# A change to a kernel

A Trainium2 kernel in Tile for eight cores. Each change is traced through the code before it is run; then its result is given, and at the end why.

## The inputs

From the reference program:

~~~python
kernel_name = 'mk_xattn_seq_d2_seqx_r8_d16588'
~~~

The reference program's inputs, by name, type and shape, before any split over the cores:

~~~text
x: bfloat16 [8, 100, 128]
ctx_1024: bfloat16 [8, 1444, 128]
L0_xattn_wq: bfloat16 [128, 1024]
L0_xattn_wk: bfloat16 [128, 1024]
L0_xattn_wv: bfloat16 [128, 1024]
L0_xattn_wo: bfloat16 [1024, 128]
L0_xattn_norm_w: bfloat16 [128]
~~~

## The kernel

This version passes the check below.

~~~python
from concourse import bass, mybir
from concourse.masks import make_identity
BF = mybir.dt.bfloat16
F32 = mybir.dt.float32
ALU = mybir.AluOpType
ACT = mybir.ActivationFunctionType
AX = mybir.AxisListType
ET = mybir.EngineType
NQ, D, NH = 100, 128, 16
NKV = 1444
NT = 12
KT = [122, 122] + [120] * 10
OFF = [sum(KT[:t]) for t in range(NT)]
KW = [128 if t % 4 < 3 and t != 1 or t == NT - 1 else KT[t] for t in range(NT)]
GROUPS = [(0, 4), (4, 4), (8, 4), (12, 4)]
LAST = len(GROUPS) - 1
DIRECT = 10
SHIFT2 = 30.0
def input_shard_spec():
    b = ("core_a", "core_b", "hbm")
    return {
        "x": (b, None, None), "ctx_1024": (b, None, None), "L0_xattn_wv": (None, b), "L0_xattn_wo": (b, None),
    }
def kernel(tc, ins, outs):
    with tc.manual_schedule(engines={ET.PE, ET.Activation, ET.DVE, ET.SP, ET.Pool}):
        body(tc, ins, outs)
def body(tc, ins, outs):
    nc = tc.nc
    x, ctx = ins["x"], ins["ctx_1024"]
    wq, wk, wv, wo = (ins["L0_xattn_" + k] for k in ("wq", "wk", "wv", "wo"))
    nw = ins["L0_xattn_norm_w"]
    out = outs[0]
    v, s, g, pe, sy = nc.vector, nc.scalar, nc.gpsimd, nc.tensor, nc.sync
    with tc.sbuf_pool(name="sb", bufs=1) as sb, tc.sbuf_pool(name="pp", bufs=20) as pp, tc.sbuf_pool(
        name="pl", bufs=2
    ) as pl, tc.psum_pool(name="ps", bufs=4) as ps, tc.psum_pool(name="pc", bufs=2) as pc, tc.psum_pool(
        name="pm", bufs=2
    ) as pm:
        x_sb = sb.tile([NQ, D], BF, name="x_sb")
        nw_sb = sb.tile([D, 1], BF, name="nw_sb")
        wq_sb = sb.tile([D, 256], BF, name="wq_sb")
        wk_sb = sb.tile([D, 256], BF, name="wk_sb")
        wq_my = sb.tile([D, 128], BF, name="wq_my")
        wk_my = sb.tile([D, 128], BF, name="wk_my")
        wv_sb = sb.tile([D, 128], BF, name="wv_sb")
        wo_bd = sb.tile([128, 2, D], BF, name="wo_bd")
        cn = sb.tile([122, NT, D], BF, name="cn")
        ca = sb.tile([122, NT, 132], BF, name="ca")
        c_main = ctx[0, 0:1440, :].rearrange("(p t) d -> p t d", t=NT)
        c_rest = ctx[0, 1440:1444, :].rearrange("(p t) d -> p t d", t=2)
        sy.dma_start(out=x_sb[:], in_=x[0, :, :])
        g.dma_start(out=nw_sb[:], in_=nw[:].unsqueeze(1))
        sy.dma_start(out=wq_sb[:], in_=wq[:, 0:256])
        sy.dma_start(out=wk_sb[:], in_=wk[:, 0:256])
        sy.dma_start(out=cn[0:120, 0:4, :], in_=c_main[:, 0:4, :])
        sy.dma_start(out=cn[120:122, 0:2, :], in_=c_rest)
        pid = sy.partition_id()
        sy.dma_start(out=wq_my[:], in_=wq[:, bass.ds(pid * 128, 128)])
        sy.dma_start(out=wk_my[:], in_=wk[:, bass.ds(pid * 128, 128)])
        sy.dma_start(out=cn[0:120, 4:NT, :], in_=c_main[:, 4:NT, :])
        sy.dma_start(out=wv_sb[:], in_=wv[:, :])
        ones = sb.tile([128, 128], BF, name="ones")
        v.memset(ones[:], 1.0)
        ident = sb.tile([128, 128], BF, name="ident")
        make_identity(nc, ident[:])
        g.memset(wo_bd[:], 0.0)
        sy.dma_start(out=wo_bd[0:64, 0, :], in_=wo[0:64, :])
        sy.dma_start(out=wo_bd[64:128, 1, :], in_=wo[64:128, :])
        eps = sb.tile([128, 1], F32, name="eps")
        v.memset(eps[:], 1e-6)
        tiny = sb.tile([128, 2], F32, name="tiny")
        s.preload_act_table_set("natural_log_exp_and_others")
        wkT_bd = sb.tile([128, 2, D], BF, name="wkT_bd")
        g.memset(wkT_bd[:], 0.0)
        qT = sb.tile([128, 2, 2, NQ], BF, name="qT")
        v.memset(qT[:], 0.0)
        cT = sb.tile([D, NKV + 8], BF, name="cT")
        v.memset(cT[:, NKV : NKV + 8], 0.0)
        v.memset(ca[:, :, D : D + 1], 1.0)
        rl_all = sb.tile([128, 17], F32, name="rl_all")
        v.memset(rl_all[:], 1.0)
        mine = sb.tile([NQ, D], BF, name="mine")
        identf = sb.tile([128, 128], F32, name="identf")
        g.tensor_copy(identf[:], ident[:])
        def warm(n, w=128):
            d = pc.tile([128, 512], F32, name="c")
            for _ in range(n):
                pe.matmul(d[:, 0:w], lhsT=ones[:, 0:128], rhs=ones[:, 0:w], start=True, stop=True)
        def warm2(n):
            d = pc.tile([128, 512], F32, name="c")
            for _ in range(n):
                pe.matmul(d[:, 0:128], lhsT=ones[:, 0:128], rhs=ones[:, 0:128], start=True, stop=True)
        wqT = sb.tile([128, D], BF, name="wqT")
        wvT = sb.tile([128, D], BF, name="wvT")
        wkT = sb.tile([128, 2, D], BF, name="wkT")
        m_my = sb.tile([128, 2 * D], BF, name="m_my")
        m_all = sb.tile([128, 8, 2 * D], BF, name="m_all")
        o_my = sb.tile([128, 2 * D], BF, name="o_my")
        o_all = sb.tile([128, 8, 2 * D], BF, name="o_all")
        def share(dst, src):
            with tc.collective(replica_groups=[list(range(8))], shared_outs=[dst[:]], sems=1) as cc:
                (recv,) = cc.sems
                cc.remote_dma_broadcast_einops(dst[:], src[:], remote_sem=recv, repeat="R p f -> S p R f")
                cc.wait_inc(recv, 16, acquire=[dst[:]])
        def transpose(pool, tag, src, evacs, k=128):
            t_ps = pool.tile([128, 1024], BF, name=tag)
            pe.transpose(t_ps[:, 0:k], src, ident[0:k, 0:k])
            for f in evacs:
                f(t_ps)
        xsq = sb.tile([NQ, D], F32, name="xsq")
        st = sb.tile([NQ, 4], F32, name="st")
        dg = sb.tile([NQ, NQ], F32, name="dg")
        onesf = sb.tile([NQ, 128], F32, name="onesf")
        g.memset(onesf[:], 1.0)
        rb = sb.tile([128, 1, NQ], F32, name="rb")
        xT = sb.tile([D, NQ], BF, name="xT")
        xnT = sb.tile([D, NQ], BF, name="xnT")
        qk = sb.tile([D, NH * NQ], BF, name="qk")
        ctp = {}
        def ctx_evac(b, eng):
            o, w = OFF[b * 4], sum(KT[b * 4 : b * 4 + 4])
            eng(cT[:, o : o + w], ctp[b][:, 0:w])
        def ctx_transpose(b, eng):
            t_ps = pm.tile([128, 1024], BF, name="m")
            o = OFF[b * 4]
            for t in range(b * 4, b * 4 + 4):
                k = KT[t]
                pe.transpose(t_ps[:, OFF[t] - o : OFF[t] - o + k], cn[0:k, t, :], ident[0:k, 0:k])
            ctp[b] = t_ps
            if eng:
                ctx_evac(b, eng)
        qkp = {}
        def qk_evac(p0, n, eng):
            eng(qk[:, p0 * NQ : (p0 + n) * NQ], qkp[p0][:, 0 : n * NQ])
        def qk_proj(p0, n):
            qkp[p0] = k_ps = pm.tile([128, 512], F32, name="m")
            for h in range(p0, p0 + n):
                pe.matmul(
                    k_ps[:, (h - p0) * NQ : (h - p0 + 1) * NQ], lhsT=m_all[:, h // 2, (h % 2) * D : (h % 2 + 1) * D],
                    rhs=xnT[:], start=True, stop=True,
                )
        vcopy, scopy = v.tensor_copy, s.copy
        warm(16)
        transpose(pm, "m", x_sb[:], [lambda p: v.tensor_scalar(xT[:], p[:, 0:NQ], nw_sb[:], None, op0=ALU.mult)], NQ)
        s.activation(xsq[:], x_sb[:], ACT.Square, accum_out=st[:, 0:1])
        s.activation(st[:, 1:2], st[:, 0:1], ACT.Ln, bias=eps[0:NQ], scale=1.0 / D)
        s.activation(st[:, 2:3], st[:, 1:2], ACT.Exp, scale=-0.5)
        v.tensor_scalar(dg[:], identf[0:NQ, 0:NQ], st[:, 2:3], None, op0=ALU.mult)
        warm(5)
        for par, ev in ((1, scopy), (0, vcopy)):
            q_ps = ps.tile([128, 512], F32, name="s")
            for j in range(2):
                pe.matmul(
                    q_ps[:, j * NQ : (j + 1) * NQ], lhsT=wq_sb[:, j * D : (j + 1) * D], rhs=xT[:],
                    start=True, stop=True,
                )
            r = slice(par * 64, par * 64 + 64)
            ev(qT[r, :, par, :], q_ps[r, 0 : 2 * NQ].rearrange("p (j q) -> p j q", j=2))
        t_ps = pm.tile([128, 1024], BF, name="m")
        for j in range(2):
            pe.transpose(t_ps[:, j * D : (j + 1) * D], wk_sb[:, j * D : (j + 1) * D], ident[:])
        s.copy(wkT[:], t_ps[:, 0 : 2 * D].rearrange("p (j d) -> p j d", j=2))
        r_ps = ps.tile([128, 512], F32, name="s")
        pe.matmul(r_ps[:, 0:NQ], lhsT=onesf[:], rhs=dg[:], start=True, stop=True)
        v.tensor_copy(rb[:, 0, :], r_ps[:, 0:NQ])
        warm(0)
        c_ps = pm.tile([128, 1024], BF, name="m")
        def c_part(t0, eng):
            for t in (t0, t0 + 1):
                pe.transpose(c_ps[:, OFF[t] : OFF[t] + KT[t]], cn[0 : KT[t], t, :], ident[0 : KT[t], 0 : KT[t]])
            o, w = OFF[t0], KT[t0] + KT[t0 + 1]
            eng(cT[:, o : o + w], c_ps[:, o : o + w])
        k_ps = [ps.tile([128, 512], F32, name="s"), pc.tile([128, 512], F32, name="c")]
        for j in range(2):
            pe.matmul(
                k_ps[j][:, 0:200], lhsT=wkT[:, j, :], rhs=qT[:, j, :, :].rearrange("p t q -> p (t q)"),
                start=True, stop=True,
            )
            v.tensor_tensor(
                qk[:, j * 200 : (j + 1) * 200].rearrange("p (t q) -> p t q", t=2),
                k_ps[j][:, 0:200].rearrange("p (t q) -> p t q", t=2), rb[:].to_broadcast([128, 2, NQ]), op=ALU.mult,
            )
        c_part(0, scopy)
        g.tensor_tensor(xnT[:], xT[:], rb[:, 0, :], op=ALU.mult)
        warm(3)
        def m_a():
            transpose(pm, "m", wq_my[:], [lambda p: v.tensor_copy(wqT[:], p[:, 0:128])])
        def m_b():
            transpose(pm, "m", wk_my[:], [
                lambda p: v.tensor_copy(wkT_bd[0:64, 0, :], p[0:64, 0:128]),
                lambda p: v.tensor_copy(wkT_bd[64:128, 1, :], p[64:128, 0:128]),
            ])
        def m_c():
            o_ps = pm.tile([128, 512], F32, name="m")
            pe.matmul(
                o_ps[:, 0:256], lhsT=wqT[:], rhs=wkT_bd[:].rearrange("p t d -> p (t d)"), start=True, stop=True
            )
            v.tensor_copy(m_my[:], o_ps[:, 0:256])
            share(m_all, m_my)
        sy.dma_start(out=ca[0:120, :, 0:D], in_=c_main)
        sy.dma_start(out=ca[120:122, 0:2, 0:D], in_=c_rest)
        def wvo_a():
            transpose(pm, "m", wv_sb[:], [lambda p: v.tensor_copy(wvT[:], p[:, 0:128])])
        def wvo_b():
            o_ps = pm.tile([128, 512], F32, name="m")
            pe.matmul(
                o_ps[:, 0:256], lhsT=wvT[:], rhs=wo_bd[:].rearrange("p t d -> p (t d)"), start=True, stop=True
            )
            v.tensor_copy(o_my[:], o_ps[:, 0:256])
            share(o_all, o_my)
        def wvo(h):
            return o_all[:, h // 2, (h % 2) * D : (h % 2 + 1) * D]
        CT = sb.tile([D, NH * NQ], BF, name="CT")
        xa = sb.tile([NQ, D], F32, name="xa")
        steps = [(gi, t) for gi in range(len(GROUPS)) for t in range(NT)]
        acc, pts, lss, aps = {}, {}, {}, {}
        def score_first():
            w, k = KW[0], KT[0]
            pts[0] = pt = pp.tile([128, 400], BF, name="pt")
            for a in (0, 200):
                sp = ps.tile([128, 512], F32, name="s")
                pe.matmul(sp[0:w, 0:200], lhsT=cT[:, 0:w], rhs=qk[:, a : a + 200], start=True, stop=True)
                s.activation(pt[0:k, a : a + 200], sp[0:k, 0:200], ACT.Exp)
        def score(i):
            if i == 0:
                return score_first()
            gi, t = steps[i]
            q0, n, k = GROUPS[gi][0] * NQ, GROUPS[gi][1] * NQ, KT[t]
            sp = ps.tile([128, 512], F32, name="s")
            w = KW[t]
            pe.matmul(sp[0:w, 0:n], lhsT=cT[:, OFF[t] : OFF[t] + w], rhs=qk[:, q0 : q0 + n], start=True, stop=True)
            pt = pp.tile([128, 400], BF, name="pt")
            s.activation(pt[0:k, 0:n], sp[0:k, 0:n], ACT.Exp)
            pts[i] = pt
        def add(i):
            gi, t = steps[i]
            n, k = GROUPS[gi][1] * NQ, KT[t]
            if gi == LAST and t >= DIRECT:
                return
            eng = v if t % 3 else g
            if t < 3:
                lss[gi, t] = pts[i]
            else:
                ls = lss[gi, t % 3]
                eng.tensor_tensor(ls[0:k, 0:n], ls[0:k, 0:n], pts[i][0:k, 0:n], op=ALU.add)
        def merge(gi, j):
            n, k = GROUPS[gi][1] * NQ, KT[j]
            a, b = lss[gi, 1], lss[gi, j]
            v.tensor_tensor(a[0:k, 0:n], a[0:k, 0:n], b[0:k, 0:n], op=ALU.add)
        def pv(i):
            gi, t = steps[i]
            n, k = GROUPS[gi][1] * NQ, KT[t]
            if t == 0:
                acc[gi] = pc.tile([128, 512], F32, name="c")
            pe.matmul(
                acc[gi][:, 0:n], lhsT=cn[0:k, t, :], rhs=pts[i][0:k, 0:n], start=(t == 0), stop=(t == NT - 1)
            )
        def evac(gi):
            p0, nh = GROUPS[gi]
            v.tensor_copy(CT[:, p0 * NQ : (p0 + nh) * NQ], acc[gi][:, 0 : nh * NQ])
        def l_mm(l_ps, src, k, nh, first, last):
            n = nh * NQ
            for h in range(nh):
                w = min(128, n - h * NQ)
                pe.matmul(
                    l_ps[0:w, h : h + 1], lhsT=src[0:k, h * NQ : h * NQ + w], rhs=ones[0:k, 0:1],
                    start=(first and h == 0), stop=last, skip_group_check=True,
                )
        def sums(gi):
            aps[gi, "l"] = l_ps = pm.tile([128, 512], F32, name="m")
            l_mm(l_ps, lss[gi, 1], 122, GROUPS[gi][1], True, True)
        def recip(gi):
            p0, nh = GROUPS[gi]
            v.reciprocal(rl_all[0:NQ, p0 : p0 + nh], aps[gi, "l"][0:NQ, 0:nh])
        def a_mm(gi):
            p0, nh = GROUPS[gi]
            aps[gi] = pm.tile([128, 512], F32, name="m")
            for h in range(nh):
                pe.matmul(
                    aps[gi][0:NQ, h * D : (h + 1) * D], lhsT=CT[:, (p0 + h) * NQ : (p0 + h + 1) * NQ],
                    rhs=wvo(p0 + h), start=True, stop=True,
                )
        def a_add(gi, h):
            p = GROUPS[gi][0] + h
            v.scalar_tensor_tensor(
                xa[:], aps[gi][0:NQ, h * D : (h + 1) * D], rl_all[0:NQ, p : p + 1], xa[:] if p else x_sb[:],
                op0=ALU.mult, op1=ALU.add,
            )
        LAG = 3
        todo = {
            0: [lambda: c_part(2, vcopy)],
            1: [m_a, lambda: ctx_transpose(1, vcopy)],
            2: [m_b],
            3: [m_c],
            5: [lambda: ctx_transpose(2, vcopy)],
            6: [wvo_a],
            7: [wvo_b],
        }
        for gi in range(1, len(GROUPS)):
            e = gi * NT - (4 if gi > 1 else 3)
            todo.setdefault(e, []).append(lambda gi=gi: qk_proj(*GROUPS[gi]))
            todo.setdefault(e + 1, []).append(lambda gi=gi: qk_evac(*GROUPS[gi], scopy))
        def later(i, f, *a):
            todo.setdefault(i, []).append(lambda: f(*a))
        for gi in range(LAST):
            e = (gi + 1) * NT
            a = e + 6
            later(e + 1, merge, gi, 2)
            later(e + 2, merge, gi, 0)
            for d, f in ((e + 3, evac), (e + 5, sums), (e + 6, recip), (a, a_mm)):
                later(d, f, gi)
            for h in range(GROUPS[gi][1]):
                later(a + 1 + h, a_add, gi, h)
        n_steps = len(steps)
        first_adds = {i: [] for i in range(8)}
        first_adds.update({8: range(0, 5), 9: (5, 6), 10: (7, 8, 9), 11: (10,), 12: (11,)})
        for i in range(n_steps):
            score(i)
            for j in first_adds.get(i, [i - 1]):
                add(j)
            if i >= LAG:
                pv(i - LAG)
            for f in todo.get(i, []):
                f()
        p0, nh = GROUPS[LAST]
        l_ps = pm.tile([128, 512], F32, name="m")
        a3, a2, a1 = range(n_steps - 3, n_steps)
        def l_acc(j):
            l_mm(l_ps, lss[LAST, j], KT[j], nh, j == 1, False)
        def l_pt(i):
            l_mm(l_ps, pts[i], KT[steps[i][1]], nh, False, i == a1)
        pv(a3)
        l_acc(1)
        pv(a2)
        l_acc(2)
        l_acc(0)
        pv(a1)
        l_pt(a2)
        l_pt(a1)
        warm2(4)
        c0 = p0 * NQ
        s.copy(CT[:, c0 : c0 + NQ], acc[LAST][:, 0:NQ])
        s.copy(CT[:, c0 + NQ : c0 + nh * NQ], acc[LAST][:, NQ : nh * NQ])
        a_ps = [ps.tile([128, 512], F32, name="s") for _ in range(nh)]
        for h in range(nh):
            pe.matmul(
                a_ps[h][0:NQ, 0:D], lhsT=CT[:, c0 + h * NQ : c0 + (h + 1) * NQ], rhs=wvo(p0 + h), start=True, stop=True
            )
        rl = rl_all[0:NQ, p0 : p0 + nh]
        v.reciprocal(rl, l_ps[0:NQ, 0:nh])
        xp_ps = pm.tile([128, 512], F32, name="m")
        pe.matmul(xp_ps[:, 0:NQ], lhsT=xa[:], rhs=identf[0:NQ, 0:NQ], start=True, stop=False)
        warm2(5)
        a_sb = sb.tile([NQ, nh, D], BF, name="a_sb")
        for h in range(nh):
            if h % 2:
                s.mul(a_sb[:, h, :], a_ps[h][0:NQ, 0:D], rl[:, h : h + 1])
            else:
                v.tensor_scalar(a_sb[:, h, :], a_ps[h][0:NQ, 0:D], rl[:, h : h + 1], None, op0=ALU.mult)
            pe.matmul(xp_ps[:, 0:NQ], lhsT=a_sb[:, h, :], rhs=ident[0:NQ, 0:NQ], start=False, stop=(h == nh - 1))
        warm2(6)
        xpT = sb.tile([D, NQ], BF, name="xpT")
        s.copy(xpT[:], xp_ps[:, 0:NQ])
        blocks = [(0, 2), (2, 6), (6, 10), (10, 12)]
        s2 = [ps.tile([128, 512], F32, name="s") for _ in blocks]
        for sp, (t0, t1) in zip(s2, blocks):
            for t in range(t0, t1):
                pe.matmul(
                    sp[:, (t - t0) * NQ : (t - t0 + 1) * NQ], lhsT=cT[:, OFF[t] : OFF[t] + 128], rhs=xpT[:],
                    start=True, stop=True,
                )
        for h in range(nh):
            v.scalar_tensor_tensor(
                xa[:], a_ps[h][0:NQ, 0:D], rl[:, h : h + 1], xa[:], op0=ALU.mult, op1=ALU.add
            )
        p2 = sb.tile([122, NT, NQ], BF, name="p2")
        for sp, (t0, t1) in zip(s2, blocks):
            s.activation(
                p2[:, t0:t1, :], sp[0:122, 0 : (t1 - t0) * NQ].rearrange("p (t q) -> p t q", q=NQ), ACT.Exp,
                bias=-SHIFT2,
            )
        c2 = pc.tile([128, 512], F32, name="c")
        for t in range(NT):
            k = KT[t]
            pe.matmul(c2[0:NQ, 0:129], lhsT=p2[0:k, t, :], rhs=ca[0:k, t, 0:129], start=(t == 0), stop=(t == NT - 1))
        rl2 = rl_all[0:NQ, NH : NH + 1]
        v.reciprocal(rl2, c2[0:NQ, 128:129])
        v.scalar_tensor_tensor(mine[:], c2[0:NQ, 0:D], rl2, xa[:], op0=ALU.mult, op1=ALU.add)
        okt = sb.tile([128, 2, NH + 1], F32, name="okt")
        cnt = sb.tile([128, 1], BF, name="cnt")
        fl = sb.tile([1, 1], F32, name="fl")
        v.tensor_scalar(okt[:, 0, :], rl_all[:], 1e-30, None, op0=ALU.is_gt)
        v.scalar_tensor_tensor(
            okt[:, 1, :], rl_all[:], 1e26, okt[:, 0, :], op0=ALU.is_lt, op1=ALU.mult, accum_out=cnt[:]
        )
        f_ps = pm.tile([128, 512], F32, name="m")
        pe.matmul(f_ps[0:1, 0:1], lhsT=cnt[:], rhs=ones[:, 0:1], start=True, stop=True)
        v.tensor_scalar(fl[:], f_ps[0:1, 0:1], 128.0 * (NH + 1) - 0.5, None, op0=ALU.is_gt)
        H = NQ // 2
        every = sb.tile([H, 8, 2 * D], BF, name="every")
        fe = sb.tile([1, 8, 1], F32, name="fe")
        ov = out[:, :, :].rearrange("r (p t) d -> p r (t d)", t=2)
        parts = [(0, 26), (26, H)]
        with tc.collective(replica_groups=[list(range(8))], shared_outs=[every[:], fe[:]], sems=3) as cc:
            for (a, b), sem in zip(parts, cc.sems):
                cc.remote_dma_broadcast_einops(
                    every[a:b], mine[2 * a : 2 * b, :], remote_sem=sem, repeat="R (p t) f -> S p R (t f)", sizes={"t": 2}
                )
            cc.remote_dma_broadcast_einops(fe[:], fl[:], remote_sem=cc.sems[2], repeat="R p f -> S p R f")
            for (a, b), sem in zip(parts, cc.sems):
                cc.wait_inc(sem, 16, acquire=[every[a:b]])
            cc.wait_inc(cc.sems[2], 16, acquire=[fe[:]])
        for a, b in parts:
            sy.dma_start(out=ov[a:b], in_=every[a:b])
        fs = sb.tile([1, 1], F32, name="fs")
        fi = sb.tile([1, 1], mybir.dt.int32, name="fi")
        v.tensor_reduce(fs[:], fe[:, :, 0], axis=AX.X, op=ALU.add)
        v.tensor_scalar(fi[:], fs[:], 7.5, None, op0=ALU.is_lt)
        bad = nc.values_load(fi[0:1, 0:1], min_val=0, max_val=1)
        def row_softmax(lhs, m, dst):
            sp = [ps.tile([128, 512], F32, name="s") for _ in range(3)]
            w = [sum(KT[b * 4 : b * 4 + 4]) for b in range(3)]
            mx = fbp.tile([128, 8], F32, name="mx")
            p = fbp.tile([128, NKV], BF, name="p")
            pT = fbp.tile([122, NT, 128], BF, name="pT")
            for b in range(3):
                o = OFF[b * 4]
                pe.matmul(sp[b][0:m, 0 : w[b]], lhsT=lhs, rhs=cT[:, o : o + w[b]], start=True, stop=True)
                v.tensor_reduce(mx[0:m, b : b + 1], sp[b][0:m, 0 : w[b]], axis=AX.X, op=ALU.max)
            v.tensor_reduce(mx[0:m, 3:4], mx[0:m, 0:3], axis=AX.X, op=ALU.max)
            v.tensor_scalar(mx[0:m, 3:4], mx[0:m, 3:4], -1.0, None, op0=ALU.mult)
            for b in range(3):
                o = OFF[b * 4]
                s.activation(
                    p[0:m, o : o + w[b]], sp[b][0:m, 0 : w[b]], ACT.Exp, bias=mx[0:m, 3:4],
                    accum_out=mx[0:m, 4 + b : 5 + b],
                )
            v.tensor_reduce(mx[0:m, 7:8], mx[0:m, 4:7], axis=AX.X, op=ALU.add)
            v.reciprocal(mx[0:m, 7:8], mx[0:m, 7:8])
            for b in range(3):
                tp = pm.tile([128, 1024], BF, name="m")
                for t in range(b * 4, b * 4 + 4):
                    o = (t % 4) * 128
                    pe.transpose(tp[0 : KT[t], o : o + m], p[0:m, OFF[t] : OFF[t] + KT[t]], ident[0:m, 0:m])
                for t in range(b * 4, b * 4 + 4):
                    o = (t % 4) * 128
                    v.tensor_copy(pT[0 : KT[t], t, 0:m], tp[0 : KT[t], o : o + m])
            c = pc.tile([128, 512], F32, name="c")
            for t in range(NT):
                k = KT[t]
                pe.matmul(c[0:m, 0:D], lhsT=pT[0:k, t, 0:m], rhs=cn[0:k, t, :], start=(t == 0), stop=(t == NT - 1))
            v.tensor_scalar(dst, c[0:m, 0:D], mx[0:m, 7:8], None, op0=ALU.mult)
        with tc.If(bad != 0):
            with tc.sbuf_pool(name="fb", bufs=2) as fbp:
                with tc.For_i(0, NH * NQ, NQ) as q0:
                    lq = fbp.tile([D, NQ], BF, name="lq")
                    v.tensor_copy(lq[:], qk[:, bass.ds(q0, NQ)])
                    cf = fbp.tile([NQ, D], BF, name="cf")
                    row_softmax(lq[:], NQ, cf[:])
                    tp = pm.tile([128, 1024], BF, name="m")
                    pe.transpose(tp[:, 0:NQ], cf[:], ident[0:NQ, 0:NQ])
                    v.tensor_copy(CT[:, bass.ds(q0, NQ)], tp[:, 0:NQ])
                aT2 = ps.tile([128, 512], F32, name="s")
                a2 = ps.tile([128, 512], F32, name="s")
                for p in range(NH):
                    cq = CT[:, p * NQ : (p + 1) * NQ]
                    pe.matmul(aT2[:, 0:NQ], lhsT=wvo(p), rhs=cq, start=(p == 0), stop=False)
                    pe.matmul(a2[0:NQ, 0:D], lhsT=cq, rhs=wvo(p), start=(p == 0), stop=(p == NH - 1))
                pe.matmul(aT2[:, 0:NQ], lhsT=x_sb[:], rhs=ident[0:NQ, 0:NQ], start=False, stop=True)
                xpT2 = fbp.tile([D, NQ], BF, name="xpT2")
                v.tensor_copy(xpT2[:], aT2[:, 0:NQ])
                xa2 = fbp.tile([NQ, D], F32, name="xa2")
                v.tensor_tensor(xa2[:], a2[0:NQ, 0:D], x_sb[:], op=ALU.add)
                c2f = fbp.tile([NQ, D], F32, name="c2f")
                row_softmax(xpT2[:], NQ, c2f[:])
                fin = fbp.tile([128, D], BF, name="fin")
                v.memset(fin[:], 0.0)
                v.tensor_tensor(fin[0:NQ, :], c2f[:], xa2[:], op=ALU.add)
                ev2 = fbp.tile([128, 8, D], BF, name="ev2")
                with tc.collective(replica_groups=[list(range(8))], shared_outs=[ev2[:]], sems=1) as cc:
                    (recv,) = cc.sems
                    cc.remote_dma_broadcast_einops(ev2[:], fin[:], remote_sem=recv, repeat="R p f -> S p R f")
                    cc.wait_inc(recv, 16, acquire=[ev2[:]])
                sy.dma_start(out=out[:, :, :].rearrange("r q d -> q r d"), in_=ev2[0:NQ, :, :])
~~~

## The check

Each version is built for the chip and then run in the instruction-level simulator with its race detector on. The run must end, and the outputs must be finite and agree with the reference within bounds. A version can fail by a data race, a semaphore race, a deadlock, NaN or inf, wrong values, a read of memory that it has not written, or a refusal by the build. The simulator fills memory that was never written with NaN and refuses most reads of bytes that still belong to an earlier tile. Tile gives a tile its slot at its first write; tiles of one tag take their slots in the order in which the code first writes them, while other ready work may be reordered; a deadlock over slots is found when the kernel is built.

## Change 1, to the kernel above

~~~diff
--- before.py
+++ after.py
@@ -12,7 +12,7 @@
 KT = [122, 122] + [120] * 10
 OFF = [sum(KT[:t]) for t in range(NT)]
 KW = [128 if t % 4 < 3 and t != 1 or t == NT - 1 else KT[t] for t in range(NT)]
-GROUPS = [(0, 4), (4, 4), (8, 4), (12, 4)]
+GROUPS = [(0, 4), (4, 5), (9, 4), (13, 3)]
 LAST = len(GROUPS) - 1
 DIRECT = 10
 SHIFT2 = 30.0
@@ -43,7 +43,7 @@
         wq_my = sb.tile([D, 128], BF, name="wq_my")
         wk_my = sb.tile([D, 128], BF, name="wk_my")
         wv_sb = sb.tile([D, 128], BF, name="wv_sb")
-        wo_bd = sb.tile([128, 2, D], BF, name="wo_bd")
+        wo_sb = sb.tile([128, D], BF, name="wo_sb")
         cn = sb.tile([122, NT, D], BF, name="cn")
         ca = sb.tile([122, NT, 132], BF, name="ca")
         c_main = ctx[0, 0:1440, :].rearrange("(p t) d -> p t d", t=NT)
@@ -59,21 +59,16 @@
         sy.dma_start(out=wk_my[:], in_=wk[:, bass.ds(pid * 128, 128)])
         sy.dma_start(out=cn[0:120, 4:NT, :], in_=c_main[:, 4:NT, :])
         sy.dma_start(out=wv_sb[:], in_=wv[:, :])
+        sy.dma_start(out=wo_sb[:], in_=wo[:, :])
         ones = sb.tile([128, 128], BF, name="ones")
         v.memset(ones[:], 1.0)
         ident = sb.tile([128, 128], BF, name="ident")
         make_identity(nc, ident[:])
-        g.memset(wo_bd[:], 0.0)
-        sy.dma_start(out=wo_bd[0:64, 0, :], in_=wo[0:64, :])
-        sy.dma_start(out=wo_bd[64:128, 1, :], in_=wo[64:128, :])
         eps = sb.tile([128, 1], F32, name="eps")
         v.memset(eps[:], 1e-6)
         tiny = sb.tile([128, 2], F32, name="tiny")
         s.preload_act_table_set("natural_log_exp_and_others")
-        wkT_bd = sb.tile([128, 2, D], BF, name="wkT_bd")
-        g.memset(wkT_bd[:], 0.0)
-        qT = sb.tile([128, 2, 2, NQ], BF, name="qT")
-        v.memset(qT[:], 0.0)
+        qT = sb.tile([128, 2, NQ], BF, name="qT")
         cT = sb.tile([D, NKV + 8], BF, name="cT")
         v.memset(cT[:, NKV : NKV + 8], 0.0)
         v.memset(ca[:, :, D : D + 1], 1.0)
@@ -93,6 +88,7 @@
         wqT = sb.tile([128, D], BF, name="wqT")
         wvT = sb.tile([128, D], BF, name="wvT")
         wkT = sb.tile([128, 2, D], BF, name="wkT")
+        wkT_my = sb.tile([128, D], BF, name="wkT_my")
         m_my = sb.tile([128, 2 * D], BF, name="m_my")
         m_all = sb.tile([128, 8, 2 * D], BF, name="m_all")
         o_my = sb.tile([128, 2 * D], BF, name="o_my")
@@ -147,19 +143,14 @@
         s.activation(st[:, 2:3], st[:, 1:2], ACT.Exp, scale=-0.5)
         v.tensor_scalar(dg[:], identf[0:NQ, 0:NQ], st[:, 2:3], None, op0=ALU.mult)
         warm(5)
-        for par, ev in ((1, scopy), (0, vcopy)):
-            q_ps = ps.tile([128, 512], F32, name="s")
-            for j in range(2):
-                pe.matmul(
-                    q_ps[:, j * NQ : (j + 1) * NQ], lhsT=wq_sb[:, j * D : (j + 1) * D], rhs=xT[:],
-                    start=True, stop=True,
-                )
-            r = slice(par * 64, par * 64 + 64)
-            ev(qT[r, :, par, :], q_ps[r, 0 : 2 * NQ].rearrange("p (j q) -> p j q", j=2))
         t_ps = pm.tile([128, 1024], BF, name="m")
         for j in range(2):
             pe.transpose(t_ps[:, j * D : (j + 1) * D], wk_sb[:, j * D : (j + 1) * D], ident[:])
         s.copy(wkT[:], t_ps[:, 0 : 2 * D].rearrange("p (j d) -> p j d", j=2))
+        for j, ev in ((0, vcopy), (1, scopy)):
+            q_ps = ps.tile([128, 512], F32, name="s")
+            pe.matmul(q_ps[:, 0:NQ], lhsT=wq_sb[:, j * D : (j + 1) * D], rhs=xT[:], start=True, stop=True)
+            ev(qT[:, j, :], q_ps[:, 0:NQ])
         r_ps = ps.tile([128, 512], F32, name="s")
         pe.matmul(r_ps[:, 0:NQ], lhsT=onesf[:], rhs=dg[:], start=True, stop=True)
         v.tensor_copy(rb[:, 0, :], r_ps[:, 0:NQ])
@@ -170,43 +161,37 @@
                 pe.transpose(c_ps[:, OFF[t] : OFF[t] + KT[t]], cn[0 : KT[t], t, :], ident[0 : KT[t], 0 : KT[t]])
             o, w = OFF[t0], KT[t0] + KT[t0 + 1]
             eng(cT[:, o : o + w], c_ps[:, o : o + w])
+        c_part(0, scopy)
         k_ps = [ps.tile([128, 512], F32, name="s"), pc.tile([128, 512], F32, name="c")]
         for j in range(2):
-            pe.matmul(
-                k_ps[j][:, 0:200], lhsT=wkT[:, j, :], rhs=qT[:, j, :, :].rearrange("p t q -> p (t q)"),
-                start=True, stop=True,
-            )
+            for a in range(2):
+                h = slice(a * 64, a * 64 + 64)
+                pe.matmul(k_ps[j][:, a * NQ : (a + 1) * NQ], lhsT=wkT[h, j, :], rhs=qT[h, j, :], start=True, stop=True)
             v.tensor_tensor(
                 qk[:, j * 200 : (j + 1) * 200].rearrange("p (t q) -> p t q", t=2),
                 k_ps[j][:, 0:200].rearrange("p (t q) -> p t q", t=2), rb[:].to_broadcast([128, 2, NQ]), op=ALU.mult,
             )
-        c_part(0, scopy)
         g.tensor_tensor(xnT[:], xT[:], rb[:, 0, :], op=ALU.mult)
         warm(3)
+        def pair(lhsT, rhs, dst):
+            o_ps = pm.tile([128, 512], F32, name="m")
+            for a in range(2):
+                h = slice(a * 64, a * 64 + 64)
+                pe.matmul(o_ps[:, a * D : (a + 1) * D], lhsT=lhsT[h, :], rhs=rhs[h, :], start=True, stop=True)
+            v.tensor_copy(dst[:], o_ps[:, 0:256])
         def m_a():
-            transpose(pm, "m", wq_my[:], [lambda p: v.tensor_copy(wqT[:], p[:, 0:128])])
+            transpose(pc, "c", wq_my[:], [lambda p: v.tensor_copy(wqT[:], p[:, 0:128])])
         def m_b():
-            transpose(pm, "m", wk_my[:], [
-                lambda p: v.tensor_copy(wkT_bd[0:64, 0, :], p[0:64, 0:128]),
-                lambda p: v.tensor_copy(wkT_bd[64:128, 1, :], p[64:128, 0:128]),
-            ])
+            transpose(pc, "c", wk_my[:], [lambda p: v.tensor_copy(wkT_my[:], p[:, 0:128])])
         def m_c():
-            o_ps = pm.tile([128, 512], F32, name="m")
-            pe.matmul(
-                o_ps[:, 0:256], lhsT=wqT[:], rhs=wkT_bd[:].rearrange("p t d -> p (t d)"), start=True, stop=True
-            )
-            v.tensor_copy(m_my[:], o_ps[:, 0:256])
+            pair(wqT, wkT_my, m_my)
             share(m_all, m_my)
         sy.dma_start(out=ca[0:120, :, 0:D], in_=c_main)
         sy.dma_start(out=ca[120:122, 0:2, 0:D], in_=c_rest)
         def wvo_a():
             transpose(pm, "m", wv_sb[:], [lambda p: v.tensor_copy(wvT[:], p[:, 0:128])])
         def wvo_b():
-            o_ps = pm.tile([128, 512], F32, name="m")
-            pe.matmul(
-                o_ps[:, 0:256], lhsT=wvT[:], rhs=wo_bd[:].rearrange("p t d -> p (t d)"), start=True, stop=True
-            )
-            v.tensor_copy(o_my[:], o_ps[:, 0:256])
+            pair(wvT, wo_sb, o_my)
             share(o_all, o_my)
         def wvo(h):
             return o_all[:, h // 2, (h % 2) * D : (h % 2 + 1) * D]
@@ -216,7 +201,7 @@
         acc, pts, lss, aps = {}, {}, {}, {}
         def score_first():
             w, k = KW[0], KT[0]
-            pts[0] = pt = pp.tile([128, 400], BF, name="pt")
+            pts[0] = pt = pp.tile([128, 500], BF, name="pt")
             for a in (0, 200):
                 sp = ps.tile([128, 512], F32, name="s")
                 pe.matmul(sp[0:w, 0:200], lhsT=cT[:, 0:w], rhs=qk[:, a : a + 200], start=True, stop=True)
@@ -229,7 +214,7 @@
             sp = ps.tile([128, 512], F32, name="s")
             w = KW[t]
             pe.matmul(sp[0:w, 0:n], lhsT=cT[:, OFF[t] : OFF[t] + w], rhs=qk[:, q0 : q0 + n], start=True, stop=True)
-            pt = pp.tile([128, 400], BF, name="pt")
+            pt = pp.tile([128, 500], BF, name="pt")
             s.activation(pt[0:k, 0:n], sp[0:k, 0:n], ACT.Exp)
             pts[i] = pt
         def add(i):
@@ -272,18 +257,18 @@
         def recip(gi):
             p0, nh = GROUPS[gi]
             v.reciprocal(rl_all[0:NQ, p0 : p0 + nh], aps[gi, "l"][0:NQ, 0:nh])
-        def a_mm(gi):
-            p0, nh = GROUPS[gi]
+        def a_mm(gi, h0, h1):
+            p0 = GROUPS[gi][0]
             aps[gi] = pm.tile([128, 512], F32, name="m")
-            for h in range(nh):
+            for h in range(h0, h1):
                 pe.matmul(
-                    aps[gi][0:NQ, h * D : (h + 1) * D], lhsT=CT[:, (p0 + h) * NQ : (p0 + h + 1) * NQ],
+                    aps[gi][0:NQ, (h - h0) * D : (h - h0 + 1) * D], lhsT=CT[:, (p0 + h) * NQ : (p0 + h + 1) * NQ],
                     rhs=wvo(p0 + h), start=True, stop=True,
                 )
-        def a_add(gi, h):
+        def a_add(gi, h0, h):
             p = GROUPS[gi][0] + h
             v.scalar_tensor_tensor(
-                xa[:], aps[gi][0:NQ, h * D : (h + 1) * D], rl_all[0:NQ, p : p + 1], xa[:] if p else x_sb[:],
+                xa[:], aps[gi][0:NQ, (h - h0) * D : (h - h0 + 1) * D], rl_all[0:NQ, p : p + 1], xa[:] if p else x_sb[:],
                 op0=ALU.mult, op1=ALU.add,
             )
         LAG = 3
@@ -307,10 +292,15 @@
             a = e + 6
             later(e + 1, merge, gi, 2)
             later(e + 2, merge, gi, 0)
-            for d, f in ((e + 3, evac), (e + 5, sums), (e + 6, recip), (a, a_mm)):
+            for d, f in ((e + 3, evac), (e + 5, sums), (e + 6, recip)):
                 later(d, f, gi)
-            for h in range(GROUPS[gi][1]):
-                later(a + 1 + h, a_add, gi, h)
+            nh = GROUPS[gi][1]
+            for h0 in range(0, nh, 3):
+                h1 = min(nh, h0 + 3)
+                later(a, a_mm, gi, h0, h1)
+                for h in range(h0, h1):
+                    later(a + 1 + h - h0, a_add, gi, h0, h)
+                a += 2
         n_steps = len(steps)
         first_adds = {i: [] for i in range(8)}
         first_adds.update({8: range(0, 5), 9: (5, 6), 10: (7, 8, 9), 11: (10,), 12: (11,)})
~~~

### Trace

1. The diff, hunk by hunk.
 - `GROUPS` becomes 4, 5, 4, 3 heads.
 - `wo_bd` becomes `wo_sb` [128, 128], with one load from `wo[:, :]`; its memset goes.
 - `wkT_bd` and its memset go; `qT` shrinks to [128, 2, NQ] and loses its memset.
 - `wkT_my` is added.
 - The q projection moves behind the wk transpose: one "s" tile per j, evacuated over all 128 partitions.
 - `c_part(0, scopy)` moves ahead of `k_ps`.
 - Each `k_ps[j]` gets two matmuls over partitions 0:64 and 64:128, into columns 0:100 and 100:200.
 - `pair` does the same into an "m" tile; `m_a` and `m_b` move to pool `pc`, tag "c".
 - `pt` grows to 500 columns.
 - `a_mm` and `a_add` work in chunks of three heads, and the schedule loop shifts `a` by 2 per chunk.

2. Group sizes. The starts 0, 4, 9, 13 with counts 4, 5, 4, 3 cover heads 0 to 15. The widest score is 500 fp32 = 2000 bytes, inside a 2048-byte bank; `qk_proj(4, 5)` fills the same 500. `l_mm` for h = 4 takes w = min(128, 500 - 400) = 100, so it ends at column 500 of `pt`. `score_first` writes only 400 columns, and group 0 reads n = 400. These fit.

3. Space. `pt` grows from 800 to 1000 bytes over 20 buffers, 4000 bytes more per partition. `qT` falls from 800 to 400, `wo_bd` from 512 to 256, and `wkT_bd` (512) gives way to `wkT_my` (256). Net growth is about 3 KiB. Large tiles such as `cn` 3072, `ca` 3168, `cT` 2904, `m_all`, `o_all` and `every` 4096 each, and `pt` 20000 stay far below the usable 208 KiB.

4. Are removed zeros still needed? `qT[:, j, :]` is written whole by `ev(qT[:, j, :], q_ps[:, 0:NQ])`, `wkT_my` whole by `m_b`, and `wo_sb` whole by its DMA. The block-diagonal zeros only cancelled the other head's 64 rows; contracting over `h` alone gives the same product. Partition 64a+i of `wkT[:, j, :]` and of `qT[:, j, :]` is the same head dimension. Values agree.

5. Does "c" run out of slots? The `warm` tiles, `k_ps[1]`, then `m_a` at step 1 and `m_b` at step 2 each have a single evacuation that follows directly. `acc[0]` first writes in `pv(0)` at step 3, after both. Two buffers turn over without a cycle. In "m", `c_ps` is last used at step 0 by `c_part(2, vcopy)`, so it too is released.

6. The new half-height matmuls:
`pe.matmul(k_ps[j][:, a * NQ : (a + 1) * NQ], lhsT=wkT[h, j, :], rhs=qT[h, j, :], start=True, stop=True)`.
For j = 0, a = 0 the operands start at partition 0 with K = 64; for a = 1 they start at 64 with K = 64. These are different row tiles of the array. Both outputs cover 128 partitions of one bank, bytes 0 to 399 and 400 to 799 of `k_ps[0]`. Columns are disjoint and nothing accumulates, so `start=True` clearing the bank's bits costs no data. Is the bank shared legally?

7. The Trainium skill's PSUM page says different row tiles cannot access one PSUM bank at the same time, that software must synchronise them, and that two such writes into one bank and quadrant raise a collision: error 1004 at four or more fp32 columns. Here there are 100 columns. The TensorE page says matmuls in distinct row groups run concurrently, starting about 4 ns apart, though in program order; issue order on the queue therefore does not separate the writes. Between a = 0 and a = 1 the code has no other instruction, wait or evacuation; the `v.tensor_tensor` that reads the bank follows both. Tile gives two TensorE instructions queue order only and excepts precisely this case from its bank protection. Nothing printed separates the two writes: a PSUM bank conflict.

8. The same pattern recurs in `pair`: `o_ps[:, 0:128]` from rows 0:64 and `o_ps[:, 128:256]` from rows 64:128, back to back in one "m" tile, in `m_c` at step 3 and `wvo_b` at step 7. The replaced code used one K = 128 matmul against zero-padded weights in each case, and had no row tiles.

9. The chunked residual. For gi = 0: e = 12, a = 18, nh = 4. Chunk 0:3 puts `a_mm` at 18 and `a_add` for h = 0, 1, 2 at 19, 20, 21. Then a = 20: chunk 3:4 puts `a_mm` at 20 and `a_add` for h = 3 at 21. Does h = 2 still see its tile? `a_mm` runs `aps[gi] = pm.tile(...)`, and `a_add` looks up `aps[gi]` when called. At step 21, `a_add(0, 0, 2)` reads columns 256:384 of the second tile, which received only columns 0:128. Those bytes were not written under that tile. A second fault follows, certain on every schedule.

10. For gi = 1 (a = 30) the second `a_mm` at 32 writes columns 0:256, and h = 2 at 33 again reads 256:384. gi = 2 repeats gi = 0. The last group has its own tail with three "s" tiles of one head each, and is unaffected.

11. Remaining moves. `c_part(0, scopy)` ahead of `k_ps` writes `cT` columns 0:244 before `score(0)` reads 0:128. `wo_sb` is loaded before `pair(wvT, wo_sb, o_my)`. Both close.

12. Weighing. The unwritten read in step 9 is certain but comes at score step 21. The row-tile conflict in step 7 arises before score step 0, in the first `k_ps` pair, with no ordering on any schedule. It should be met first, as a bank conflict; the unwritten read is the alternative if the detector lets two TensorE writes through.

Verdict before the run: it fails with a data race (chance of passing: 3 in 100).

### Result

The version failed with a data race.

~~~text
concourse.bass_interp.WorkerRaceCondition: Worker process crashed during simulation: 1 (exit code 1), 2 (exit code 1), 3 (exit code 1), 4 (exit code 1), 5 (exit code 1), 6 (exit code 1), 7 (exit code 1), 8 (exit code 1)
Worker 1 raised bass_rust.PsumBankConflict: PSUM bank conflict (core 0): PE WRITE(s_222) and the earlier PE WRITE(s_222) both use PSUM bank 1, partitions 0-31, and nothing orders them: the earlier instruction is PE instruction #59 and engine PE is only synchronized with PE instructions through #50. PSUM collision: two Tensor Engine matmuls from different row tiles (stationary operands at SBUF partitions 0 and 64, tiling mode 64x128) write the same PSUM bank quadrant (partitions 0-127 and 0-127) without ordering. The PE array runs different row tiles of one tiling mode concurrently; on trn2 thi [cut]
Prior Instruction I-224 :  PE Matmult wait:S[DVE_88]>=8 out=[dt.float32@s_222_set:[[512, 128], [1, 100]]] in=[dt.bfloat16@qT_148_set:[[200, 64], [1, 100]], dt.bfloat16@wkT_159_set:[[256, 64], [1, 128]]] start_tensor_calc=True stop_tensor_calc=True tile_size=(64, 128) tile_position=(0, 0) ldweights=False  layer=timed_kernel
Current Instruction I-225 :  PE Matmult out=[dt.float32@s_222_set+100:[[512, 128], [1, 100]]] in=[dt.bfloat16@qT_148_set+12800:[[200, 64], [1, 100]], dt.bfloat16@wkT_159_set+16384:[[256, 64], [1, 128]]] start_tensor_calc=True stop_tensor_calc=True tile_size=(64, 128) tile_position=(64, 0) ldweights=False  update:S[PE_88]+=2 layer=timed_kernel
Prior Instruction Traceback:
File "kernel.py", line 26, in kernel
body(tc, ins, outs)
File "kernel.py", line 169, in body
pe.matmul(k_ps[j][:, a * NQ : (a + 1) * NQ], lhsT=wkT[h, j, :], rhs=qT[h, j, :], start=True, stop=True)
~~~

## Trying a fix

Step 7 found it: I-224 at tile_position (0, 0) and I-225 at (64, 0) write `s_222`, bank 1, unordered. Each row half needs its own PSUM tile, as do step 8's halves in `pair`. Step 9's late `aps[gi]` lookup needs a key per chunk.

~~~diff
--- before.py
+++ after.py
@@ -163,21 +163,21 @@
             eng(cT[:, o : o + w], c_ps[:, o : o + w])
         c_part(0, scopy)
-        k_ps = [ps.tile([128, 512], F32, name="s"), pc.tile([128, 512], F32, name="c")]
-        for j in range(2):
-            for a in range(2):
-                h = slice(a * 64, a * 64 + 64)
-                pe.matmul(k_ps[j][:, a * NQ : (a + 1) * NQ], lhsT=wkT[h, j, :], rhs=qT[h, j, :], start=True, stop=True)
+        for a in range(2):
+            h = slice(a * 64, a * 64 + 64)
+            k_ps = ps.tile([128, 512], F32, name="s")
+            for j in range(2):
+                pe.matmul(k_ps[:, j * NQ : (j + 1) * NQ], lhsT=wkT[h, j, :], rhs=qT[h, j, :], start=True, stop=True)
             v.tensor_tensor(
-                qk[:, j * 200 : (j + 1) * 200].rearrange("p (t q) -> p t q", t=2),
-                k_ps[j][:, 0:200].rearrange("p (t q) -> p t q", t=2), rb[:].to_broadcast([128, 2, NQ]), op=ALU.mult,
+                qk[:, 0:400].rearrange("p (j q) -> p j q", j=2)[:, :, a * NQ : (a + 1) * NQ],
+                k_ps[:, 0:200].rearrange("p (j q) -> p j q", j=2), rb[:].to_broadcast([128, 2, NQ]), op=ALU.mult,
             )
         g.tensor_tensor(xnT[:], xT[:], rb[:, 0, :], op=ALU.mult)
         warm(3)
         def pair(lhsT, rhs, dst):
-            o_ps = pm.tile([128, 512], F32, name="m")
             for a in range(2):
                 h = slice(a * 64, a * 64 + 64)
-                pe.matmul(o_ps[:, a * D : (a + 1) * D], lhsT=lhsT[h, :], rhs=rhs[h, :], start=True, stop=True)
-            v.tensor_copy(dst[:], o_ps[:, 0:256])
+                o_ps = pm.tile([128, 512], F32, name="m")
+                pe.matmul(o_ps[:, 0:D], lhsT=lhsT[h, :], rhs=rhs[h, :], start=True, stop=True)
+                v.tensor_copy(dst[:, a * D : (a + 1) * D], o_ps[:, 0:D])
         def m_a():
             transpose(pc, "c", wq_my[:], [lambda p: v.tensor_copy(wqT[:], p[:, 0:128])])
@@ -260,8 +260,8 @@
         def a_mm(gi, h0, h1):
             p0 = GROUPS[gi][0]
-            aps[gi] = pm.tile([128, 512], F32, name="m")
+            aps[gi, h0] = pm.tile([128, 512], F32, name="m")
             for h in range(h0, h1):
                 pe.matmul(
-                    aps[gi][0:NQ, (h - h0) * D : (h - h0 + 1) * D], lhsT=CT[:, (p0 + h) * NQ : (p0 + h + 1) * NQ],
+                    aps[gi, h0][0:NQ, (h - h0) * D : (h - h0 + 1) * D], lhsT=CT[:, (p0 + h) * NQ : (p0 + h + 1) * NQ],
                     rhs=wvo(p0 + h), start=True, stop=True,
                 )
@@ -269,5 +269,5 @@
             p = GROUPS[gi][0] + h
             v.scalar_tensor_tensor(
-                xa[:], aps[gi][0:NQ, (h - h0) * D : (h - h0 + 1) * D], rl_all[0:NQ, p : p + 1], xa[:] if p else x_sb[:],
+                xa[:], aps[gi, h0][0:NQ, (h - h0) * D : (h - h0 + 1) * D], rl_all[0:NQ, p : p + 1], xa[:] if p else x_sb[:],
                 op0=ALU.mult, op1=ALU.add,
             )
@@ -301,5 +301,5 @@
                 for h in range(h0, h1):
                     later(a + 1 + h - h0, a_add, gi, h0, h)
-                a += 2
+                a += 3
         n_steps = len(steps)
         first_adds = {i: [] for i in range(8)}
~~~

Each bank now receives one row tile only, and each chunk keeps its own tile. With `a += 2`, chunk 0, `qk_proj` and chunk 1 would overlap as three "m" tiles over two slots; `a += 3` puts the second `a_mm` after the last add of the first. Both `k_ps` tiles now rotate through four "s" slots, each read promptly. The remaining risk is a fault in the row-tile operands or in the strided `qk` view. It looks small. Chance of passing: 86 in 100.

The patched version passed the check.

The run confirms that the patched version passes; it was not run on a chip. The patch cures the conflict and keeps the half-height matmuls. It gives up the "c" slot for `k_ps[1]`. "Each bank now receives one row tile only" holds per PSUM tile: full-height matmuls reuse the banks later. No run tested `a += 3` alone; it moves the second `a_mm` one step later, though chunk 0's last add never waits for chunk 1.

## Why change 1 failed

The deciding rule stands in the message and in the Trainium skill's PSUM page: different row tiles of one tiling mode may not write one bank and quadrant at the same time, and software must order them. Before the change, full-height matmuls against zero-padded operands protected these lines, since they had no separate row tiles. A chip would be harmed: the skill page measured error 1004 for such pairs at four or more fp32 columns.

The trace in hindsight. The forecast was right, and steps 6 and 7 decided it. The message settles the doubt whether the detector lets two TensorE writes through. Step 8's repeat in `pair` holds from the code; it was not run alone.

Step 9's unwritten read recounts correctly for group 0, and step 10 agrees for group 1. No run showed this fault; the patched version keys the tiles as `aps[gi, h0]`, so it lacks it. Step 5 is false in one detail: the `warm` tiles have no evacuation, since only their own matmuls write them and nothing reads them. Its conclusion that "c" turns over does not depend on that.

To carry over. When a zero-padded full-height matmul is split into matmuls over partitions 0:64 and 64:128, check that the two row tiles never write the same PSUM bank and quadrant, or are ordered by a wait; disjoint columns of one bank are not enough.
